# A change to a kernel

A Trainium2 kernel in raw Bass. Each change is traced through the code before it is run; then its result is given, and at the end why.

## The inputs

The reference program's inputs, by name, type and shape:

~~~text
L0_attn_a_x: float32 [8, 256, 128]
L0_attn_a_Wq: float32 [128, 1024]
L0_attn_a_Wk: float32 [128, 1024]
L0_attn_a_Wv: float32 [128, 1024]
L0_attn_a_Wo: float32 [1024, 128]
L0_attn_a_bo: float32 [128]
L0_attn_b_W_in: float32 [772, 128]
L0_attn_b_conv_w: float32 [512, 4]
L0_attn_b_conv_b: float32 [512]
L0_attn_b_dt_bias: float32 [4]
L0_attn_b_A_log: float32 [4]
L0_attn_b_D: float32 [4]
L0_attn_b_norm_w: float32 [256]
L0_attn_b_W_out: float32 [128, 256]
L0_ffn_shared_w1: float32 [512, 128]
L0_ffn_shared_w2: float32 [128, 512]
L0_ffn_experts_w1: float32 [8, 512, 128]
L0_ffn_experts_w2: float32 [8, 128, 512]
L0_ffn_gate_w: float32 [8, 128]
~~~

## The kernel

This version passes the check below. Parts that the changes do not touch are left out, as marked.

~~~python
from contextlib import ExitStack
import numpy as np
import concourse.bass as bass
from concourse import mybir
from concourse.alu_op_type import AluOpType as ALU
F32 = mybir.dt.float32
F32R = mybir.dt.float32r
BF16 = mybir.dt.bfloat16
I32 = mybir.dt.int32
U32 = mybir.dt.uint32
ACT = mybir.ActivationFunctionType
AX = mybir.AxisListType
P = 128
B, N, D = 8, 256, 128
T = B * N // P
TB = N // P
GROUP = 4
GROUPS = T // GROUP
NH = 4
HD = 64
CH = NH * HD
TAPS = 4
CP = 3 * P
XBC = CH + NH
STREAM = 96
H, DH = 16, 64
PAIRS = H // 2
EPS = 1e-5
SCALE = DH ** -0.5
LARGE = 3.0e38
def phase_semaphore(nc, sems, name):
    sems.append(nc.alloc_semaphore(name))
    return sems[-1]
def end_phase(nc, sems):
    nc.clear_and_free_semaphores(sems)
    nc.all_engine_barrier()
    sems.clear()
class Norm:
    def __init__(self, nc, ctx):
        def sb(name, shape):
            return ctx.enter_context(nc.sbuf_tensor(f"norm_{name}", shape, F32))
        self.stats = sb("stats", [P, T, 6])
        self.mv = sb("mv", [P, T, 2])
        self.veps = sb("veps", [P, T])
        self.half = sb("half", [P, T])
        self.rstd = sb("rstd", [P, T])
        self.shift = sb("shift", [P, T])
        self.xn = sb("xn", [P, T, ROW])
        self.ident = sb("ident", [P, P])
    def statistics(self, dve, X, g, mean_ok):
        tiles = range(GROUP * g, GROUP * g + GROUP)
        for t in tiles:
            dve.bn_stats(self.stats[:, t, :], X[:, t, :]).then_inc(mean_ok, 1)
        dve.wait_ge(mean_ok, 2 * GROUP * g + GROUP)
        for t in tiles:
            dve.bn_aggr(self.mv[:, t, :], self.stats[:, t, :]).then_inc(mean_ok, 1)
    def roots(self, pool, g, mean_ok, root_ok):
        s = slice(GROUP * g, GROUP * g + GROUP)
        pool.wait_ge(mean_ok, 2 * GROUP * (g + 1))
        pool.tensor_scalar(self.veps[:, s], self.mv[:, s, 1], EPS, None, ALU.add).then_inc(root_ok, 1)
        pool.wait_ge(root_ok, 3 * g + 1)
        pool.tensor_tensor(self.rstd[:, s], self.veps[:, s], self.half[:, s], ALU.pow).then_inc(root_ok, 1)
        pool.wait_ge(root_ok, 3 * g + 2)
        pool.tensor_tensor(self.shift[:, s], self.mv[:, s, 0], self.rstd[:, s], ALU.mult).then_inc(root_ok, 1)
    def normalise(self, act, X, g, root_ok, neg_ok, xn_ok):
        act.wait_ge(root_ok, 3 * (g + 1))
        s = slice(GROUP * g, GROUP * g + GROUP)
        act.activation(self.shift[:, s], self.shift[:, s], ACT.Copy, scale=-1.0).then_inc(neg_ok, 1)
        act.wait_ge(neg_ok, g + 1)
        for t in range(GROUP * g, GROUP * g + GROUP):
            act.activation(self.xn[:, t, 0:D], X[:, t, :], ACT.Identity, scale=self.rstd[:, t:t + 1],
                           bias=self.shift[:, t:t + 1]).then_inc(xn_ok, 1)
def product(pe, out, lhsT, rhs, start=True, stop=True):
    for i, (a, b) in enumerate(((0, 0), (0, 1), (1, 0))):
        last = pe.matmul(out, lhsT[a], rhs[b], start=start and i == 0, stop=stop and i == 2)
    return last
def attention_steps(behind, jobs, ahead):
    s = []
    for p in range(PAIRS):
# ... lines 80 to 86 left out
        if p == 1 and behind:
            s.append(("project", 0))
        if p >= 1:
            s.append(("turn", p - 1))
# ... lines 91 to 103 left out
    if not jobs:
        return s + [("outT", 6), ("outT", 7), ("project", 1)]
    return s + v[2] + v[3] + ([("xT", 0)] if ahead else [])
def attention_phase(nc, sems, dram, X, w, mixer_w, norm):
    QW = 3 * P
    with ExitStack() as ctx:
        def sb(name, shape, dt=F32):
            return ctx.enter_context(nc.sbuf_tensor(name, shape, dt))
        def sem(name):
            return phase_semaphore(nc, sems, name)
# ... lines 114 to 137 left out
        V = sb("V", [P, TB, H, DH + 1])
        S = sb("S", [P, 4, QW])
        low = sb("low", [P, 4, 2])
        E = sb("E", [P, 4, QW])
        ET = sb("ET", [P, 2, 2, QW])
        rden = sb("rden", [P, 2, 4])
        O = sb("O", [P, TB, H * DH])
        OT = sb("OT", [P, PAIRS, N])
        bank = [ctx.enter_context(nc.psum_tensor(f"bank{i}", [P, 512], F32)) for i in range(8)]
# ... lines 147 to 151 left out
        CLEAR = NSLOT // 3
# ... lines 153 to 166 left out
        consts = sem("consts")
# ... lines 168 to 202 left out
        WEIGHTS = {"wq": wq, "wk": wk, "wv": wv, "w_in": mixer_w["w_in"], "w_taps": mixer_w["w_taps"]}
        def v_part(i):
            return V[:, i // 2, 8 * (i % 2):8 * (i % 2) + 8, 0:DH]
        def rows(run, eng, between=lambda: None):
            run(0, attention_steps(False, True, True))
            with eng.Fori(1, B - 2) as b:
                run(b, attention_steps(True, True, True))
            run(B - 2, attention_steps(True, True, False))
            between()
            run(B - 1, attention_steps(True, False, False))
        with nc.Block() as block:
# ... lines 214 to 238 left out
                def reciprocal_root(b):
                    pool.wait_ge(var_ok, b + 1)
                    pool.tensor_tensor(rstd[:, :], veps[:, :], half[:, :], ALU.pow).then_inc(rstd_ok, 1)
# ... lines 242 to 275 left out
                def add_bo(b):
                    pool.wait_ge(xn_ok, b + 1)
                    Xb = X[:, bass.ds(b * TB, TB), :]
                    pool.tensor_tensor(Xb, Xb, bo[:, :].rearrange("p (a d) -> p a d", a=1).broadcast_to([P, TB, D]),
                                       ALU.add).then_inc(xb_ok, 1)
# ... lines 281 to 283 left out
                def next_reciprocal_root(b):
                    pool.wait_ge(next_var, b + 1)
                    if not (isinstance(b, int) and b == 0):
                        pool.wait_ge(next_xn, b)
                    pool.tensor_tensor(next_rstd[:, :], next_veps[:, :], half[:, :], ALU.pow)\
                        .then_inc(next_root, 1)
# ... lines 290 to 308 left out
            def _(dve):
                def row_stats(b):
                    for t in range(TB):
                        dve.bn_stats(stats[:, t, :], X[:, bass.ds(b * TB + t, 1), :]).then_inc(mean_ok, 1)
                    dve.wait_ge(mean_ok, b * 4 + 2)
                    dve.sem_inc(passed, 1)
                    for t in range(TB):
                        dve.bn_aggr(mv[:, t, :], stats[:, t, :]).then_inc(mean_ok, 1)
                    dve.wait_ge(mean_ok, b * 4 + 4)
                    dve.tensor_scalar(veps[:, :], mv[:, :, 1], EPS, None, ALU.add).then_inc(var_ok, 1)
                def row_norm(b):
                    dve.wait_ge(rstd_ok, b + 1)
                    if not (isinstance(b, int) and b == 0):
                        dve.wait_ge(xT_ps, b)
                    for t in range(TB):
                        last = dve.tensor_scalar(xn[:, t, :], X[:, bass.ds(b * TB + t, 1), :],
                                                 mv[:, t, 0:1], rstd[:, t:t + 1], ALU.subtract, ALU.mult)
                    last.then_inc(xn_ok, 1)
                def stats_after(b):
                    dve.wait_ge(x_ok, b + 1)
                    dve.sem_inc(passed, 1)
                    for t in range(TB):
                        dve.bn_stats(next_stats[:, t, :], X[:, bass.ds(b * TB + t, 1), :]).then_inc(next_mean, 1)
                    dve.wait_ge(next_mean, b * 4 + 2)
                    dve.sem_inc(passed, 1)
                    for t in range(TB):
                        dve.bn_aggr(next_mv[:, t, :], next_stats[:, t, :]).then_inc(next_mean, 1)
                    dve.wait_ge(next_mean, b * 4 + 4)
                    dve.tensor_scalar(next_veps[:, :], next_mv[:, :, 1], EPS, None, ALU.add).then_inc(next_var, 1)
                def norm_after(b):
                    dve.wait_ge(next_root, b + 1)
                    for t in range(TB):
                        last = dve.tensor_scalar(norm.xn[:, bass.ds(b * TB + t, 1), 0:D],
                                                 X[:, bass.ds(b * TB + t, 1), :], next_mv[:, t, 0:1],
                                                 next_rstd[:, t:t + 1], ALU.subtract, ALU.mult)
                    last.then_inc(next_xn, 1)
                def xT_left(b):
                    dve.wait_ge(xT_ok, b + 1)
                    dve.tensor_tensor(xT[:, 1, :], side[:, 0:N], xT[:, 0, :], ALU.subtract).then_inc(xT_rest, 1)
                def k_out(b, p, ps):
                    dve.wait_ge(k_ps, b * PAIRS + p + 1)
                    dve.tensor_copy(kT[:, p, :], ps[:, 0:N]).then_inc(k_ok, 1)
                def v_out(b, i):
                    if i % 2:
                        dve.wait_ge(v_ps, b * 4 + i + 1)
                        dve.tensor_copy(v_part(i), v_bank[i][:, :].rearrange("p (h d) -> p h d", d=DH))\
                           .then_inc(v_odd, 1)
                def run(b, steps):
                    for step, p in steps:
# ... lines 358 to 396 left out
                        elif step == "norm":
                            row_norm(b + 2)
                        elif step == "project":
                            r = b - 1 + p
                            dve.wait_ge(y_ps, r + 1)
# ... lines 402 to 411 left out
                def weights_left(i, name):
                    dve.wait_ge(lead_ok, i + 1)
                    parts = WEIGHTS[name]
                    dve.tensor_tensor(parts[:, 1, :], w_raw[:, i % 2, 0:parts.shape[2]], parts[:, 0, :],
                                      ALU.subtract).then_inc(rest_ok, 1)
# ... lines 417 to 439 left out
                def q_out(b, p, ps):
                    act.wait_ge(q_ps, b * PAIRS + p + 1)
                    act.activation(qT[:, p, :], ps[:, 0:N], ACT.Copy).then_inc(q_ok, 1)
                def v_out(b, i):
                    if i % 2 == 0:
                        act.wait_ge(v_ps, b * 4 + i + 1)
                        act.activation(v_part(i), v_bank[i][:, :].rearrange("p (h d) -> p h d", d=DH), ACT.Copy)\
                           .then_inc(v_even, 1)
                def xT_out(b):
                    act.wait_ge(xT_ps, b + 1)
                    act.activation(xT[:, 0, :], side[:, 0:N], ACT.Copy).then_inc(xT_ok, 1)
                def weights_lead(i, name):
                    act.wait_ge(*((taps_raw, 1) if name == "w_taps" else (w_in[name], 16)))
                    parts = WEIGHTS[name]
                    act.activation(parts[:, 0, :], w_raw[:, i % 2, 0:parts.shape[2]], ACT.Copy)\
                       .then_inc(lead_ok, 1)
# ... lines 456 to 496 left out
            def _(pe):
                def parts(x, start, width):
                    return [x[:, i, start:start + width] for i in range(2)]
                def transposes_x(b):
                    pe.wait_ge(xn_ok, b + 1)
                    for t in range(TB):
                        last = pe.transpose(side[:, P * t:P * t + P], xn[:, t, :], ident[:, :])
                    last.then_inc(xT_ps, 1)
                def q_chunk(b, p, ps):
                    product(pe, ps[:, 0:N], parts(wq, P * p, P), parts(xT, 0, N)).then_inc(q_ps, 1)
                def k_chunk(b, p, ps):
                    product(pe, ps[:, 0:N], parts(wk, P * p, P), parts(xT, 0, N)).then_inc(k_ps, 1)
                def v_quarter(b, i):
                    product(pe, v_bank[i][:, :], parts(xT, P * (i // 2), P), parts(wv, 512 * (i % 2), 512))\
                        .then_inc(v_ps, 1)
                def run(b, steps):
                    behind = ("project", 0) in steps
                    jobs = ("v", 0) in steps
                    ahead = ("xT", 0) in steps
                    for step, p in steps:
# ... lines 517 to 587 left out
                        elif step == "v":
# ... lines 589 to 594 left out
                            v_quarter(b + 1, p)
                        elif step == "project":
                            r = b - 1 + p
                            pe.wait_ge(outT_ok, r * PAIRS + PAIRS)
# ... lines 599 to 626 left out
E_N = 8
HID = 512
HC = HID // P
NSLOT = 2 * B * N // P + E_N - 1
LAYERS = 2
ROW = D + 2
RESULTS = 2 * T * P
def slot_steps(eng, step, end):
    for j in range(7):
        step(j, j)
    with eng.Fori(0, 7) as i:
        for u in range(7, 11):
            step(i * 4 + u, u)
    for j in range(35, end):
        step(j, j)
def uses_before(j, n):
    return (j - n % 4) * 4
def ffn_phase(nc, sems, dram, X, w, norm, layer, out=None):
    with ExitStack() as ctx:
        def sb(name, shape, dt=F32):
            return ctx.enter_context(nc.sbuf_tensor(f"f{layer}_{name}", shape, dt))
        def sem(name):
            return phase_semaphore(nc, sems, f"f{layer}_{name}")
# ... lines 650 to 654 left out
        prior = sb("prior", [P, E_N])
# ... lines 656 to 661 left out
        L = sb("L", [P, T, E_N])
# ... lines 663 to 681 left out
        after = sb("after", [1, NSLOT, E_N])
# ... lines 683 to 692 left out
        Y = sb("Y", [P, T, 2, D])
        bank = [ctx.enter_context(nc.psum_tensor(f"f{layer}_bank{i}", [P, 512], F32)) for i in range(8)]
        consts = sem("consts")
# ... lines 696 to 731 left out
        J = NSLOT
        def add_results(eng, g, s, done):
            eng.wait_ge(so_ok, GROUPS)
            eng.wait_ge(back[g], 16)
            for k in range(2):
                eng.tensor_tensor(X[:, s, :], X[:, s, :], Y[:, s, k, :], ALU.add).then_inc(done, 1)
                eng.wait_ge(done, 2 * g + k + 1)
# ... lines 739 to 741 left out
                def load(j, n):
                    sp.dma_start(xg[:, n % 4, :], slots[bass.ds(j * P, P), :]).then_inc(xg_in[n % 4], 16)
                def step(j, n):
                    if n + 4 < J:
                        sp.wait_ge(tag_ok, j + 1)
                        load(j + 4, n)
# ... lines 748 to 789 left out
                def step(j, n):
                    pool.wait_ge(y_ok, j + 1)
                    pool.sem_inc(passed, 1)
                    pool.indirect_dma_start(
                        results, bass.IndirectOffsetOnAxis(ap=to[:, n % 4:n % 4 + 1].bitcast(U32), axis=0),
                        yo[:, n % 4, :], None).then_inc(y_out[n % 4], 16)
# ... lines 796 to 805 left out
                def chain(instruction):
                    nonlocal n
                    n += 1
                    instruction.then_inc(stat, 1)
                    dve.wait_ge(stat, n)
                def over_experts(x):
                    return x.rearrange("p (t a) -> p t a", a=1).broadcast_to([P, T, E_N])
# ... lines 813 to 864 left out
                def weights(j, n):
                    start = dve.value_load(tile_w[0:1, bass.ds(j, 1)], min_val=0, max_val=(E_N - 1) * HID)
                    if n >= 2:
                        dve.wait_ge(h_ps, j - 1)
                    dve.tensor_copy(up[:, n % 2, :], w["e1"][:, bass.ds(start, HID)]).then_inc(up_ok, 1)
                def turn_x(j, n):
                    dve.wait_ge(xt_ps, j + 1)
                    dve.tensor_copy(xgT[:, n % 2, :], bank[n % 2][:, 0:P]).then_inc(xt_ok, 1)
                def step(j, n):
                    if n + 1 < J:
                        weights(j + 1, n + 1)
                        turn_x(j + 1, n + 1)
                    if n >= 1:
                        m = (n - 1) % 4
                        if n >= 5:
                            dve.wait_ge(y_out[m], uses_before(j - 1, n - 1))
                        dve.tensor_copy(to[:, m:m + 1], xg[:, m, D:D + 1])
                        dve.tensor_copy(gate[:, m:m + 1], xg[:, m, D + 1:D + 2]).then_inc(tag_ok, 1)
# ... lines 883 to 907 left out
                def step(j, n):
                    if n < J:
                        act.wait_ge(h_ps, j + 1)
                        if n >= 2:
                            act.wait_ge(y_ps, j - 1)
                        act.activation(hT[:, n % 2, :], bank[2 + n % 2][:, :], ACT.Silu).then_inc(h_ok, 1)
                    if n >= 1:
                        act.wait_ge(tag_ok, j)
                        act.wait_ge(y_ps, j)
                        act.activation(yo[:, (n - 1) % 4, :], bank[4 + (n - 1) % 2][:, 0:D], ACT.Copy,
                                       scale=gate[:, (n - 1) % 4:(n - 1) % 4 + 1]).then_inc(y_ok, 1)
# ... lines 919 to 924 left out
                def logits(g):
                    pe.wait_ge(xT_ok, g + 1)
                    for t in range(GROUP):
                        c = P * (GROUP * g + t)
                        last = pe.matmul(bank[4 + g][:, STREAM * t:STREAM * t + STREAM], xT[:, c:c + P],
                                         w["gate"][:, :].rearrange("p (a e) -> p a e", a=1)
                                         .broadcast_to([P, STREAM // E_N, E_N]), start=True, stop=True)
                    last.then_inc(logit_ps, 1)
                def hidden(g):
                    for c in range(HC):
                        if g >= 1:
                            pe.wait_ge(sh_ok, (g - 1) * HC + c + 1)
                        pe.matmul(bank[c][:, :], w["s1"][:, P * c:P * c + P],
                                  xT[:, g * GROUP * P:(g + 1) * GROUP * P], start=True, stop=True)\
                          .then_inc(sh_ps, 1)
                def shared_out(g):
                    pe.wait_ge(sh_ok, (g + 1) * HC)
                    if g >= 1:
                        pe.wait_ge(so_ok, g)
                    for t in range(GROUP):
                        for c in range(HC):
                            last = pe.matmul(bank[6][:, D * t:D * t + D], hT_s[:, g % 2, c, P * t:P * t + P],
                                             w["s2"][:, D * c:D * c + D], start=(c == 0), stop=(c == HC - 1))
                    last.then_inc(so_ps, 1)
# ... lines 949 to 969 left out
                def turn_x(j, n):
                    pe.wait_ge(xg_in[n % 4], uses_before(j, n) + 16)
                    if n >= 2:
                        pe.wait_ge(xt_ok, j - 1)
                    pe.transpose(bank[n % 2][:, 0:P], xg[:, n % 4, 0:D], ident[:, :]).then_inc(xt_ps, 1)
# ... lines 975 to 1002 left out
def mixer_phase(nc, sems, dram, X, mixer_w, norm):
    ROWS = 2
    G = B // ROWS
    GT = ROWS * TB
    BLK = 3
    with ExitStack() as ctx:
        def sb(name, shape, dt=F32):
            return ctx.enter_context(nc.sbuf_tensor(f"m_{name}", shape, dt))
        def sem(name):
            return phase_semaphore(nc, sems, f"m_{name}")
# ... lines 1013 to 1020 left out
        PAD = 4
# ... lines 1022 to 1041 left out
        U = sb("U", [P, ROWS, TAPS - 1 + N])
# ... lines 1043 to 1055 left out
        bank = [ctx.enter_context(nc.psum_tensor(f"m_bank{i}", [P, 512], F32)) for i in range(8)]
# ... lines 1057 to 1059 left out
        consts = sem("consts")
# ... lines 1061 to 1083 left out
        z_ok = sem("z_ok")
        xbc_ps = sem("xbc_ps")
        tap_ok = sem("tap_ok")
        conv = sem("conv")
# ... lines 1088 to 1108 left out
        with nc.Block() as block:
# ... lines 1110 to 1123 left out
                                 .broadcast_to([P, r, P])).then_inc(spread_rest if g else spread_in, 16)
            @block.gpsimd
            def _(pool):
                pool.memset(upto[:, :], 1.0).then_inc(consts, 1)
                pool.memset(mask[:, :, :], 1.0).then_inc(consts, 1)
                pool.memset(U[:, :, 0:TAPS - 1], 0.0).then_inc(consts, 1)
                pool.memset(xT[:, :, :, 0:PAD].bitcast(F32), 0.0).then_inc(consts, 1)
                pool.wait_ge(consts, 4)
                for tri in (upto[:, :], mask[:, 0, :], mask[:, 2, :]):
                    pool.affine_select(out=tri, in_=tri, compare_op=ALU.is_ge, fill=0.0,
                                       base=0, pattern=[[1, P]], channel_multiplier=-1).then_inc(consts, 1)
                def over(x, n):
                    return x.rearrange("p (h a) -> p h a", a=1).broadcast_to([P, NH, n])
                def far_exponents(g):
                    pool.wait_ge(end_ok, 2 if g else 1)
                    if g >= 2:
                        pool.wait_ge(y_ps, (g - 1) * ROWS)
                    s = g % 2
                    for q in range(ROWS):
                        near = (g * GT + q * TB) * NH
                        far = near + NH
                        pool.tensor_tensor(decay[:, s, q, 1, :, :], spread[:, far:far + NH, :],
                                           over(to_end[:, near:near + NH], P), ALU.add).then_inc(far_ok, 1)
                def skip(g):
                    pool.wait_ge(xs_ok, 2 * (g + 1))
                    if g >= 1:
                        pool.wait_ge(y1_ok, g * ROWS)
                    for t in range(GT):
                        last = pool.tensor_tensor(xskip[:, t, :].rearrange("p (h d) -> p h d", h=NH),
                                                  xs[:, t, :].rearrange("p (h d) -> p h d", h=NH),
                                                  over(d_skip[:, :], HD), ALU.mult)
                    last.then_inc(skip_ok, 1)
                def mean_square(g):
                    pool.wait_ge(msq_ok, g + 1)
                    if g >= 1:
                        pool.wait_ge(x_ok, g * GT)
                    pool.tensor_tensor(yr[:, :], msq[:, :], norm.half[:, 0:GT], ALU.pow).then_inc(yr_ok, 1)
                pool.wait_ge(p_in, 48)
                far_exponents(0)
                for g in range(G):
                    skip(g)
                    if g + 1 < G:
                        far_exponents(g + 1)
                    if g >= 1:
                        mean_square(g - 1)
                        norm.roots(pool, g - 1, mean_ok, root_ok)
                mean_square(G - 1)
                norm.roots(pool, G - 1, mean_ok, root_ok)
            @block.vector
            def _(dve):
                n = 0
                def chain(instruction):
                    nonlocal n
                    n += 1
                    instruction.then_inc(stat, 1)
                    dve.wait_ge(stat, n)
                def every(x):
                    return x.rearrange("p (a h) -> p a h", a=1).broadcast_to([P, T, NH])
                for g in range(GROUPS):
                    dve.wait_ge(xT_ok, g + 1)
                    dve.tensor_tensor(xT[:, 1, 2 * g:2 * g + 2, PAD:], bank[g][:, :].rearrange("p (r l) -> p r l", l=N),
                                      xT[:, 0, 2 * g:2 * g + 2, PAD:], ALU.subtract).then_inc(xT_rest, 1)
                dve.wait_ge(p_in, 48)
                for t in range(T):
                    dve.wait_ge(z_ok, t + 1)
                    dve.tensor_tensor(raw[:, t, :], z_bank[t % 8][:, CH:XBC], dt_bias[:, :], ALU.add)\
                       .then_inc(raw_in, 1)
                dve.wait_ge(raw_in, T)
                chain(dve.tensor_scalar(mag[:, :, :], raw[:, :, :], -1.0, None, ALU.mult))
                dve.tensor_tensor(mag[:, :, :], raw[:, :, :], mag[:, :, :], ALU.max).then_inc(raw_ok, 1)
                dve.wait_ge(small_ok, 2)
                dve.tensor_scalar(onep[:, :, :], small[:, :, :], 1.0, None, ALU.add).then_inc(onep_ok, 1)
                dve.wait_ge(onep_ok, 1)
                chain(dve.tensor_scalar(step_[:, :, :], onep[:, :, :], -1.0, None, ALU.add))
                chain(dve.tensor_scalar(tiny[:, :, :], step_[:, :, :], 0.0, None, ALU.is_equal))
                chain(dve.tensor_tensor(inv[:, :, :], step_[:, :, :], tiny[:, :, :], ALU.add))
                chain(dve.reciprocal(inv[:, :, :], inv[:, :, :]))
                chain(dve.tensor_tensor(inv[:, :, :], inv[:, :, :], small[:, :, :], ALU.mult))
                chain(dve.tensor_tensor(tiny[:, :, :], tiny[:, :, :], small[:, :, :], ALU.mult))
                chain(dve.scalar_tensor_tensor(out=tiny[:, :, :], in0=raw[:, :, :], scalar=0.0, in1=tiny[:, :, :],
                                               op0=ALU.max, op1=ALU.add))
                dve.wait_ge(log_ok, 1)
                chain(dve.tensor_tensor(inv[:, :, :], inv[:, :, :], log1[:, :, :], ALU.mult))
                chain(dve.tensor_tensor(dt[:, :, :], inv[:, :, :], tiny[:, :, :], ALU.add))
                chain(dve.tensor_scalar(a_neg[:, :], a_neg[:, :], -1.0, None, ALU.mult))
                dve.tensor_tensor(dA[:, :].rearrange("p (t h) -> p t h", h=NH), dt[:, :, :], every(a_neg[:, :]),
                                  ALU.mult).then_inc(dA_ok, 1)
                dve.wait_ge(cum_ps, 1)
                dve.tensor_copy(cum[:, :], bank[5][:, 0:T * NH]).then_inc(cum_ok, 1)
                dve.wait_ge(rows_ps, 1)
                dve.tensor_copy(cum_rows[:, :], bank[6][0:T * NH, 0:P]).then_inc(rows_ok, 1)
                def convolve(g):
                    dve.wait_ge(tap_ok, g * 2 + 2)
                    a = acc[:, :].rearrange("p (r l) -> p r l", r=ROWS)
                    for k in range(TAPS - 1):
                        dve.scalar_tensor_tensor(out=a, in0=U[:, :, k:k + N], scalar=conv_w[:, 0, k:k + 1],
                                                 in1=a, op0=ALU.mult, op1=ALU.add).then_inc(conv, 1)
                        dve.wait_ge(conv, g * (TAPS - 1) + k + 1)
                def ends(c0, c1):
                    dve.tensor_tensor(to_end[:, c0:c1], spread[:, c0:c1, P - 1], cum[:, c0:c1], ALU.subtract)\
                       .then_inc(end_ok, 1)
                def near_exponents(g):
                    if g >= 2:
                        dve.wait_ge(y_ps, (g - 1) * ROWS)
                    for q in range(ROWS):
                        for u in range(TB):
                            for h in range(NH):
                                c = (g * GT + q * TB + u) * NH + h
                                last = dve.tensor_scalar(decay[:, g % 2, q, 2 * u, h, :], spread[:, c, :],
                                                         cum[:, c:c + 1], 0.0, ALU.subtract, ALU.min)
                        last.then_inc(near_ok, 1)
                def times_dt(g):
                    for q in range(ROWS):
                        dve.wait_ge(x_ps, g * ROWS + q + 1)
                        for u in range(TB):
                            t = q * TB + u
                            last = dve.tensor_tensor(
                                xdt[:, t, :].rearrange("p (h d) -> p h d", h=NH),
                                bank[q][:, CH * u:CH * u + CH].rearrange("p (h d) -> p h d", h=NH),
                                dt[:, g * GT + t, :].rearrange("p (h a) -> p h a", a=1).broadcast_to([P, NH, HD]),
                                ALU.mult)
                        last.then_inc(xdt_ok, 1)
                def products(g):
                    for q in range(ROWS):
                        i = g * ROWS + q
                        dve.wait_ge(cb_ps, i + 1)
                        dve.tensor_tensor(cb[:, q, :, :], bank[2 + q][:, 0:BLK * P].rearrange("p (k l) -> p k l", k=BLK),
                                          mask[:, :, :], ALU.mult).then_inc(cb_ok, 1)
                    for q in range(ROWS):
                        i = g * ROWS + q
                        dve.wait_ge(cb_ok, i + 1)
                        dve.wait_ge(decay_ok, i + 1)
                        M = decay[:, g % 2, q, :, :, :]
                        dve.tensor_tensor(M, M, cb[:, q, :, :].rearrange("p k (a l) -> p k a l", a=1)
                                          .broadcast_to([P, BLK, NH, P]), ALU.mult).then_inc(m_ok, 1)
                def gated(g):
                    dve.wait_ge(skip_ok, g + 1)
                    if g >= 1:
                        dve.wait_ge(ssq_ok, g * GT)
                    for q in range(ROWS):
                        i = g * ROWS + q
                        dve.wait_ge(y_ps, i + 1)
                        yq = y[:, q * TB:q * TB + TB, :].rearrange("p t c -> p (t c)")
                        dve.tensor_tensor(yq, bank[4 + q][:, :],
                                          xskip[:, q * TB:q * TB + TB, :].rearrange("p t c -> p (t c)"), ALU.add)\
                           .then_inc(y1_ok, 1)
                        dve.wait_ge(y1_ok, i + 1)
                        dve.tensor_tensor(yq, yq, z[:, g * GT + q * TB:g * GT + q * TB + TB, :]
                                          .rearrange("p t c -> p (t c)"), ALU.mult).then_inc(yg_ok, 1)
                def mean_squares(g):
                    dve.wait_ge(ssq_ok, (g + 1) * GT)
                    dve.tensor_scalar(msq[:, :], ssq[:, :], 1.0 / CH, EPS, ALU.mult, ALU.add).then_inc(msq_ok, 1)
                def residual(g):
                    dve.wait_ge(yr_ok, g + 1)
                    dve.wait_ge(o_ps, g + 1)
                    for t in range(GT):
                        Xt = X[:, g * GT + t, :]
                        dve.scalar_tensor_tensor(out=Xt, in0=bank[6][:, D * t:D * t + D], scalar=yr[:, t:t + 1],
                                                 in1=Xt, op0=ALU.mult, op1=ALU.add).then_inc(x_ok, 1)
                    dve.wait_ge(x_ok, (g + 1) * GT)
                dve.wait_ge(w_ok, 64)
                convolve(0)
                dve.wait_ge(spread_in, 16)
                ends(0, GT * NH)
                near_exponents(0)
                for g in range(G):
                    times_dt(g)
                    products(g)
                    if g >= 1:
                        mean_squares(g - 1)
                    if g == 0:
                        dve.wait_ge(spread_rest, 16 * (G - 1))
                        ends(GT * NH, T * NH)
                    if g + 1 < G:
                        convolve(g + 1)
                    if g >= 1:
                        residual(g - 1)
                        norm.statistics(dve, X, g - 1, mean_ok)
                    if g + 1 < G:
                        near_exponents(g + 1)
                    gated(g)
                mean_squares(G - 1)
                residual(G - 1)
                norm.statistics(dve, X, G - 1, mean_ok)
            @block.scalar
            def _(act):
                for g in range(GROUPS):
                    act.wait_ge(xT_ps, g + 1)
                    act.activation(xT[:, 0, 2 * g:2 * g + 2, PAD:], bank[g][:, :].rearrange("p (r l) -> p r l", l=N),
                                   ACT.Copy).then_inc(xT_ok, 1)
                for t in range(T):
                    act.wait_ge(z_ps, t + 1)
                    act.activation(z[:, t, :], z_bank[t % 8][:, 0:CH], ACT.Silu).then_inc(z_ok, 1)
                act.wait_ge(p_in, 48)
                act.activation(a_neg[:, :], a_log[:, :], ACT.Exp).then_inc(small_ok, 1)
                act.wait_ge(raw_ok, 1)
                act.activation(small[:, :, :], mag[:, :, :], ACT.Exp, scale=-1.0).then_inc(small_ok, 1)
                act.wait_ge(onep_ok, 1)
                act.activation(log1[:, :, :], onep[:, :, :], ACT.Ln).then_inc(log_ok, 1)
                def taps(g):
                    act.wait_ge(xbc_ps, g * 4 + 1)
                    act.activation(U[:, :, TAPS - 1:TAPS - 1 + N], bank[0][:, :].rearrange("p (r l) -> p r l", r=ROWS),
                                   ACT.Copy).then_inc(tap_ok, 1)
                    act.activation(acc[:, :], bank[0][:, :], ACT.Identity, bias=conv_b[:, 0:1],
                                   scale=conv_w[:, 0, TAPS - 1:TAPS]).then_inc(tap_ok, 1)
                def silu(g):
                    act.wait_ge(conv, (g + 1) * (TAPS - 1))
                    act.activation(xbc[:, 0, :], acc[:, :], ACT.Silu).then_inc(xbc_ok, 1)
                    for c in range(1, 4):
                        act.wait_ge(xbc_ps, g * 4 + c + 1)
                        act.activation(xbc[:, c, :], bank[(0, 1, 2, 7)[c]][:, :], ACT.Silu,
                                       bias=conv_b[:, c:c + 1]).then_inc(xbc_ok, 1)
                def decays(g):
                    for q in range(ROWS):
                        act.wait_ge(far_ok, g * ROWS + q + 1)
                        act.wait_ge(near_ok, g * ROWS + q + 1)
                        d = decay[:, g % 2, q, :, :, :]
                        act.activation(d, d, ACT.Exp).then_inc(decay_ok, 1)
                def copy_x(g):
                    if g >= 1:
                        act.wait_ge(skip_ok, g)
                    for q in range(ROWS):
                        act.wait_ge(xdt_ok, g * ROWS + q + 1)
                        act.activation(xs[:, q * TB:q * TB + TB, :], bank[q][:, :].rearrange("p (t c) -> p t c", t=TB),
                                       ACT.Copy).then_inc(xs_ok, 1)
                def square(g):
                    if g >= 1:
                        act.wait_ge(msq_ok, g)
                    for t in range(GT):
                        act.wait_ge(yg_ok, g * ROWS + t // TB + 1)
                        act.activation(squares[:, t, :], y[:, t, :], ACT.Square, accum_out=ssq[:, t:t + 1])\
                           .then_inc(ssq_ok, 1)
                def turned_y(g):
                    for k in range(2):
                        act.wait_ge(yT_ps, g * 2 + k + 1)
                        act.activation(yT[:, k, :], bank[4 + k][:, :], ACT.Copy, scale=norm_w[:, k:k + 1])\
                           .then_inc(yT_ok, 1)
                act.wait_ge(w_ok, 64)
                taps(0)
                silu(0)
                decays(0)
                for g in range(G):
                    copy_x(g)
                    if g >= 1:
                        square(g - 1)
                        turned_y(g - 1)
                    if g + 1 < G:
                        taps(g + 1)
                        silu(g + 1)
                        decays(g + 1)
                    if 1 <= g < G - 1:
                        norm.normalise(act, X, g - 1, root_ok, neg_ok, xn_ok)
                square(G - 1)
                turned_y(G - 1)
                for g in range(G - 2, G):
                    norm.normalise(act, X, g, root_ok, neg_ok, xn_ok)
            @block.tensor
            def _(pe):
                def gate_and_dt(g):
                    pe.wait_ge(xT_rest, g + 1)
                    for t in range(GROUP * g, GROUP * g + GROUP):
                        if 4 <= t < 8:
                            pe.wait_ge(xT_rest, t - 3)
                        elif t >= 8:
                            pe.wait_ge(z_ok, t - 7)
                            pe.wait_ge(raw_in, t - 7)
                        c = PAD + P * (t % TB)
                        product(pe, z_bank[t % 8][:, 0:XBC], [xT[:, i, t // TB, c:c + P] for i in range(2)],
                                [w_in[:, i, 0:XBC] for i in range(2)]).then_inc(z_ps, 1)
                for g in range(GROUPS):
                    for t in range(GROUP):
                        last = pe.transpose(bank[g][:, P * t:P * t + P], norm.xn[:, GROUP * g + t, 0:D], ident[:, :])
                    last.then_inc(xT_ps, 1)
                for g in range(GROUPS):
                    gate_and_dt(g)
                def tokens(g, late):
                    return [xT[:, i, ROWS * g:ROWS * g + ROWS, PAD - late:PAD - late + N] for i in range(2)]
                def project_first(g):
                    product(pe, bank[0][:, :], [w_in[:, i, XBC:XBC + P] for i in range(2)], tokens(g, 0))\
                        .then_inc(xbc_ps, 1)
                def project_rest(g):
                    for c in range(1, 4):
                        for k in range(TAPS):
                            j = CP * k + P * (c - 1)
                            last = product(pe, bank[(0, 1, 2, 7)[c]][:, :], [w_taps[:, i, j:j + P] for i in range(2)],
                                           tokens(g, TAPS - 1 - k), start=(k == 0), stop=(k == TAPS - 1))
                        last.then_inc(xbc_ps, 1)
                pe.wait_ge(z_ok, T)
                pe.wait_ge(raw_in, T)
                project_first(0)
                pe.wait_ge(consts, 7)
                pe.wait_ge(dA_ok, 1)
                pe.matmul(bank[5][:, 0:T * NH], upto[:, :], dA[:, :], start=True, stop=True).then_inc(cum_ps, 1)
                pe.wait_ge(cum_ok, 1)
                pe.transpose(bank[6][0:T * NH, 0:P], cum[:, :], ident[:, :]).then_inc(rows_ps, 1)
                project_rest(0)
                def turn_x(g):
                    pe.wait_ge(xbc_ok, g * 4 + 4)
                    for q in range(ROWS):
                        for u in range(TB):
                            for k in range(2):
                                last = pe.transpose(bank[q][:, CH * u + P * k:CH * u + P * k + P],
                                                    xbc[:, k, P * (q * TB + u):P * (q * TB + u) + P], ident[:, :])
                        last.then_inc(x_ps, 1)
                def scores(g):
                    for q in range(ROWS):
                        s = N * q
                        pe.matmul(bank[2 + q][:, 0:N], xbc[:, 2, s:s + P], xbc[:, 3, s:s + N], start=True, stop=True)
                        pe.matmul(bank[2 + q][:, N:N + P], xbc[:, 2, s + P:s + N], xbc[:, 3, s + P:s + N],
                                  start=True, stop=True).then_inc(cb_ps, 1)
                def values(g):
                    for q in range(ROWS):
                        pe.wait_ge(m_ok, g * ROWS + q + 1)
                        for u in range(TB):
                            for h in range(NH):
                                for s in range(u + 1):
                                    last = pe.matmul(bank[4 + q][:, CH * u + HD * h:CH * u + HD * h + HD],
                                                     decay[:, g % 2, q, u + s, h, :],
                                                     xdt[:, q * TB + s, HD * h:HD * h + HD],
                                                     start=(s == 0), stop=(s == u))
                        last.then_inc(y_ps, 1)
                def turn_y(g):
                    pe.wait_ge(yg_ok, g * ROWS + ROWS)
                    for k in range(2):
                        for t in range(GT):
                            last = pe.transpose(bank[4 + k][:, P * t:P * t + P], y[:, t, P * k:P * k + P], ident[:, :])
                        last.then_inc(yT_ps, 1)
                def project_out(g):
                    pe.wait_ge(yT_ok, g * 2 + 2)
                    if g >= 1:
                        pe.wait_ge(x_ok, g * GT)
                    for t in range(GT):
                        for k in range(2):
                            last = pe.matmul(bank[6][:, D * t:D * t + D], yT[:, k, P * t:P * t + P], w_out[:, k, :],
                                             start=(k == 0), stop=(k == 1))
                    last.then_inc(o_ps, 1)
                pe.wait_ge(rows_ok, 1)
                for g in range(G):
                    turn_x(g)
                    scores(g)
                    if g >= 1:
                        turn_y(g - 1)
                    if g + 1 < G:
                        pe.wait_ge(xs_ok, g * 2 + 2)
                        project_first(g + 1)
                    if g >= 1:
                        project_out(g - 1)
                    if g + 1 < G:
                        pe.wait_ge(cb_ok, g * ROWS + 2)
                        project_rest(g + 1)
                    pe.wait_ge(xdt_ok, g * ROWS + ROWS)
                    values(g)
                turn_y(G - 1)
                project_out(G - 1)
W_SHAPES = {"s1": [P, HID], "s2": [P, HC * D], "e1": [P, E_N * HID], "e2": [P, E_N * HC * D], "gate": [P, E_N]}
def hybrid_kernel(nc, dram, out, phases="afmf"):
    dram = dict(dram)
    for layer in range(LAYERS):
        dram[f"slots{layer}"] = nc.dram_tensor(f"slots{layer}", [NSLOT * P, ROW], F32).ap()
        dram[f"results{layer}"] = nc.dram_tensor(f"results{layer}", [RESULTS + NSLOT * P, D], F32).ap()
    dram["cum_rows"] = nc.dram_tensor("cum_rows", [T * NH, P], F32).ap()
    with ExitStack() as ctx:
        X = ctx.enter_context(nc.sbuf_tensor("X", [P, T, D], F32))
        w = {n: ctx.enter_context(nc.sbuf_tensor(f"w_{n}", s, F32)) for n, s in W_SHAPES.items()}
        mixer_w = {n: ctx.enter_context(nc.sbuf_tensor(f"mixer_{n}", [P, 2, k], F32R))
                   for n, k in (("w_in", XBC + 2 * CH), ("w_taps", TAPS * CP))}
        norm = Norm(nc, ctx)
        layer = 0
        sems = []
        for i, phase in enumerate(phases):
            if phase == "a":
                attention_phase(nc, sems, dram, X, w, mixer_w, norm)
            elif phase == "f":
                ffn_phase(nc, sems, dram, X, w, norm, layer, out if i == len(phases) - 1 else None)
                layer += 1
            elif phase == "m":
                mixer_phase(nc, sems, dram, X, mixer_w, norm)
            end_phase(nc, sems)
        if phases[-1] != "f":
            with nc.semaphore("stored") as stored, nc.Block() as block:
                @block.sync
                def _(sp):
                    sp.dma_start(out.rearrange("(t p) d -> p t d", p=P), X[:, :, :]).then_inc(stored, 16)
                    sp.wait_ge(stored, 16)
def laid_out(i):
    c = np.ascontiguousarray
    a, b, f = (lambda n, k=k: np.asarray(i[k + n]) for k in ("L0_attn_a_", "L0_attn_b_", "L0_ffn_"))
    return {
        "x": c(a("x").reshape(B * N, D)), "wq": c(a("Wq")), "wk": c(a("Wk")), "wv": c(a("Wv")),
        "wo": c(a("Wo").reshape(PAIRS, P, D).transpose(1, 0, 2).reshape(P, PAIRS * D)), "bo": c(a("bo")),
        "s1": c(f("shared_w1").T),
        "s2": c(f("shared_w2").reshape(D, HC, P).transpose(2, 1, 0).reshape(P, HC * D)),
        "e1": c(f("experts_w1").transpose(2, 0, 1).reshape(D, E_N * HID)),
        "e2": c(f("experts_w2").reshape(E_N, D, HC, P).transpose(3, 0, 2, 1).reshape(P, E_N * HC * D)),
        "gate": c(f("gate_w").T),
        "w_in": c(b("W_in")[[*range(CH), *range(3 * CH, 3 * CH + NH), *range(CH, 3 * CH)]].T), "conv_w": c(b("conv_w").reshape(4, P, 4).transpose(1, 0, 2)),
        "conv_rows": c(b("conv_w")[P:].T).reshape(1, TAPS * CP),
        "conv_b": c(b("conv_b").reshape(4, P).T), "dt_bias": c(b("dt_bias").reshape(1, 4)),
        "a_log": c(b("A_log").reshape(1, 4)), "d_skip": c(b("D").reshape(1, 4)),
        "norm_w": c(b("norm_w").reshape(2, P).T),
        "w_out": c(b("W_out").T.reshape(2, P, D).transpose(1, 0, 2)),
    }
def kernel(**inputs):
    import concourse.bacc as bacc
    from concourse.bass_utils import run_bass_kernel_spmd
    nc = bacc.Bacc("TRN2", target_bir_lowering=False, num_devices=1)
    arrays = {f"in_{n}": a for n, a in laid_out(inputs).items()}
    dram = {n[3:]: nc.dram_tensor(n, list(a.shape), F32, kind="ExternalInput").ap() for n, a in arrays.items()}
    out = nc.dram_tensor("out_x", [B * N, D], F32, kind="ExternalOutput").ap()
    hybrid_kernel(nc, dram, out)
    result = run_bass_kernel_spmd(nc, [arrays], core_ids=[0])
    return result.results[0]["out_x"].reshape(B, N, D)
~~~

## The check

Each version is built for the chip and then run in the instruction-level simulator with its race detector on. The run must end, and the outputs must be finite and agree with the reference within bounds. A version can fail by a data race, a semaphore race, a deadlock, NaN or inf, wrong values, a read of memory that it has not written, or a refusal by the build. The simulator fills memory that was never written with NaN and refuses most reads of bytes that still belong to an earlier tile.

## Change 1, to the kernel above

~~~diff
--- before.py
+++ after.py
@@ -1321,7 +1321,7 @@
                 act.wait_ge(onep_ok, 1)
                 act.activation(log1[:, :, :], onep[:, :, :], ACT.Ln).then_inc(log_ok, 1)
                 def taps(g):
-                    act.wait_ge(xbc_ps, g * 4 + 1)
+                    act.wait_ge(xbc_ps, g * 4 + 2)
                     act.activation(U[:, :, TAPS - 1:TAPS - 1 + N], bank[0][:, :].rearrange("p (r l) -> p r l", r=ROWS),
                                    ACT.Copy).then_inc(tap_ok, 1)
                     act.activation(acc[:, :], bank[0][:, :], ACT.Identity, bias=conv_b[:, 0:1],
@@ -1330,7 +1330,7 @@
                     act.wait_ge(conv, (g + 1) * (TAPS - 1))
                     act.activation(xbc[:, 0, :], acc[:, :], ACT.Silu).then_inc(xbc_ok, 1)
                     for c in range(1, 4):
-                        act.wait_ge(xbc_ps, g * 4 + c + 1)
+                        act.wait_ge(xbc_ps, g * 4 + (3, 4, 1)[c - 1])
                         act.activation(xbc[:, c, :], bank[(0, 1, 2, 7)[c]][:, :], ACT.Silu,
                                        bias=conv_b[:, c:c + 1]).then_inc(xbc_ok, 1)
                 def decays(g):
@@ -1401,8 +1401,8 @@
                 def project_first(g):
                     product(pe, bank[0][:, :], [w_in[:, i, XBC:XBC + P] for i in range(2)], tokens(g, 0))\
                         .then_inc(xbc_ps, 1)
-                def project_rest(g):
-                    for c in range(1, 4):
+                def project(g, chunks):
+                    for c in chunks:
                         for k in range(TAPS):
                             j = CP * k + P * (c - 1)
                             last = product(pe, bank[(0, 1, 2, 7)[c]][:, :], [w_taps[:, i, j:j + P] for i in range(2)],
@@ -1410,13 +1410,14 @@
                         last.then_inc(xbc_ps, 1)
                 pe.wait_ge(z_ok, T)
                 pe.wait_ge(raw_in, T)
+                pe.wait_ge(consts, 7)
+                project(0, (3,))
                 project_first(0)
-                pe.wait_ge(consts, 7)
                 pe.wait_ge(dA_ok, 1)
                 pe.matmul(bank[5][:, 0:T * NH], upto[:, :], dA[:, :], start=True, stop=True).then_inc(cum_ps, 1)
                 pe.wait_ge(cum_ok, 1)
                 pe.transpose(bank[6][0:T * NH, 0:P], cum[:, :], ident[:, :]).then_inc(rows_ps, 1)
-                project_rest(0)
+                project(0, (1, 2))
                 def turn_x(g):
                     pe.wait_ge(xbc_ok, g * 4 + 4)
                     for q in range(ROWS):
@@ -1461,6 +1462,8 @@
                 for g in range(G):
                     turn_x(g)
                     scores(g)
+                    if g + 1 < G:
+                        project(g + 1, (3,))
                     if g >= 1:
                         turn_y(g - 1)
                     if g + 1 < G:
@@ -1470,7 +1473,7 @@
                         project_out(g - 1)
                     if g + 1 < G:
                         pe.wait_ge(cb_ok, g * ROWS + 2)
-                        project_rest(g + 1)
+                        project(g + 1, (1, 2))
                     pe.wait_ge(xdt_ok, g * ROWS + ROWS)
                     values(g)
                 turn_y(G - 1)
~~~

### Trace

**Step 1. The hunks, in order.**
- `taps`: wait on `xbc_ps` goes from `g * 4 + 1` to `g * 4 + 2`; it guards the ScalarE reads of `bank[0]`.
- `silu`: the wait for chunks 1, 2, 3 becomes `g * 4 + (3, 4, 1)[c - 1]`; banks 1, 2, 7 and `xbc[:, 1..3, :]`.
- `project_rest(g)` becomes `project(g, chunks)`; body otherwise the same.
- TensorE start: `consts` wait moves up, `project(0, (3,))` goes in before `project_first(0)`, and the later call becomes `project(0, (1, 2))`.
- Loop: `project(g + 1, (3,))` goes in after `scores(g)`, writing bank 7.
- Loop: `project_rest(g + 1)` becomes `project(g + 1, (1, 2))`.

No shape, tile or semaphore is added.

**Step 2. Do the new wait numbers match the new increment order?** Each chunk ends with one `.then_inc(xbc_ps, 1)`.
- g=0: chunk 3 gives 1, chunk 0 gives 2, chunk 1 gives 3, chunk 2 gives 4.
- Group 1, issued in trip g=0: chunk 3 gives 5, `project_first(1)` gives 6, chunks 1 and 2 give 7 and 8.
- Group 3, issued in trip g=2: 13, 14, 15, 16. Trip g=3 issues none, since `g + 1 < G` fails with G=4.

ScalarE waits: `taps(0)` 2, c=1 waits 3, c=2 waits 4, c=3 waits 1. For g=3 they are 14, 15, 16, 13. Each value names the chunk whose bank is read: (0,1,2,7). All increments come from TensorE, whose matmuls complete in program order according to the Trainium skill's TensorE page, so a value cannot be reached by a different chunk. The c=3 wait comes after a wait for a larger value and passes at once, with chunk 3 already complete. The counts agree.

**Step 3. First trip: is everything that chunk 3 reads written when it now runs first?** `tokens(0, TAPS - 1 - k)` gives late = 3, 2, 1, 0, so columns from `PAD - 3` = 1 are read. Columns 0 to 3 come from `pool.memset(xT[:, :, :, 0:PAD]...)`, one of four memsets counted on `consts`; three `affine_select` follow, making 7. The wait `pe.wait_ge(consts, 7)` now stands before `project(0, (3,))`, so the padding is covered. In the old order `project_first` needed no padding, which is why the wait could stand after it.

The token columns: part 0 is written by ScalarE (`xT_ok`), part 1 by VectorE after `dve.wait_ge(xT_ok, g + 1)`, counted on `xT_rest`. `gate_and_dt(g)` waits `xT_rest, g + 1` for all four groups before this code, so TensorE has seen both. `w_taps` is a tensor held outside the phases, filled through `WEIGHTS` in the attention phase; `end_phase` puts an all-engine barrier between. `j = CP * k + P * (c - 1)` for c=3, k=3 is 1152 + 256 = 1408, and 1408 + 128 = 1536 = `TAPS * CP`. In bounds.

**Step 4. Is bank 7 free at the first write?** The bank was possibly one of the `z_bank` set, whose definition is left out. Each `z_bank` is read by ScalarE (`z_ok`) and VectorE (`raw_in`). TensorE passes `z_ok, T` and `raw_in, T` before `project(0, (3,))`. Whatever the permutation, all readers have finished. Closed.

**Step 5. Bank 7 in the loop.** Question: can `project(g + 1, (3,))` overwrite bank 7 while `silu(g)` still reads chunk 3? The old place was after the `cb_ok` wait; the new one is earlier. Trip g=0: `turn_x(0)` begins with `pe.wait_ge(xbc_ok, 4)`. `silu(0)` increments `xbc_ok` for chunk 0, then c=1, 2, 3, so the fourth is exactly the instruction that reads `bank[7]`. Trip g=2: wait for 12, met by the c=3 read of group 2. No printed loop code names bank 7 elsewhere: turns use 0 and 1, scores 2 and 3, values and turned y 4 and 5, output 6. So `xbc_ok` closes it, with no bank shared with a reader.

Accumulation: k=0 passes `start=True`, so the first of 12 products clears bank 7's bits and the remaining 11 add. The group runs unbroken; other banks' starts clear only their own bank.

**Step 6. Does ScalarE now overwrite `xbc` too early?** `scores(g)` reads `xbc[:, 2]` and `xbc[:, 3]`. The c=3 wait of `silu(g + 1)` alone names only chunk 3, which follows `scores(g)` on TensorE; in-order completion already puts the scores before it. Besides, ScalarE has passed the waits for chunks 1 and 2, issued after `pe.wait_ge(cb_ok, g * ROWS + 2)`. `xbc[:, 0]` is written after `conv`, which needs `taps(g + 1)`, whose wait `(g + 1) * 4 + 2` follows `project_first(g + 1)` and hence `turn_x(g)`. Had `taps` kept `+ 1`, it would have read bank 0 after chunk 3 only; the hunk raised it. No early overwrite.

**Step 7. Banks 0, 1 and 2 in the loop.** `pe.wait_ge(xs_ok, g * 2 + 2)` still precedes `project_first(g + 1)`, and `xs_ok` follows `xdt_ok` per q, so ScalarE's and VectorE's reads of banks 0 and 1 are done. Bank 2 still has the `cb_ok` wait before chunk 2. The split leaves both guards in place.

**Step 8. Can a cycle form?** The moved `consts` wait depends only on GpSimd's opening instructions, which wait only on `consts` itself. `taps(0)` now needs two TensorE products, both before `pe.wait_ge(dA_ok, 1)`. ScalarE performs the `Exp` and `Ln` that VectorE needs for `dA` before it reaches `taps(0)`. VectorE copies `cum` and `cum_rows` before `convolve(0)`, so TensorE goes on to chunks 1 and 2 without needing ScalarE's taps. In trip g the added chunk has no wait. ScalarE does `copy_x(g)`, then `square(g - 1)`, `turned_y(g - 1)`, then `taps(g + 1)`; TensorE does `turn_y(g - 1)` before `project_first(g + 1)`, so `yT_ps` arrives first. VectorE's `times_dt(g)` needs only `x_ps`. Last trip: no chunk, no unmet wait.

**Step 9. Build.** Both calls of `project_rest` are replaced; `project` is defined before its first call, its chunks are tuples, and operands keep dtype, shape and bank size (512 fp32).

**Step 10. Weighing.** No fault was met. The riskiest new access is the earlier write of `bank[7]` after `scores(g)`; `pe.wait_ge(xbc_ok, g * 4 + 4)` in `turn_x(g)` closes it. The reordered counter is matched by `g * 4 + 2` and `(3, 4, 1)`. The forecast is that the version passes.

Verdict before the run: it passes the check (chance of passing: 95 in 100).

### Result

The version passed the check.

## Why change 1 passed

A near version failed with a data race:

~~~text
RaceCondition: Single-core race (core 0)
READ(m_xT) without proper synchronization with prior op WRITE(m_xT) which is Pool instruction #172, but this READ is only synchronized with Pool instructions through #168.
Prior Instruction I-5184 :  PL Memset out=[dt.float32@m_xT_set:[[4160, 128], [260, 16], [1, 4]]] mode=Const constant=0  update:S[m_consts]++1
Current Instruction I-5919 :  PE Matmult wait:S[m_raw_in]>=16 out=[dt.float32@m_bank7_set:[[512, 128], [1, 512]]] in=[dt.float32r@m_xT_set+1:[[4160, 128], [260, 2], [1, 256]], dt.float32r@mixer_w_taps_set+256:[[3072, 128], [1, 128]]] start_tensor_calc=True stop_tensor_calc=False tile_size=(128, 128) tile_position=(0, 0) 
~~~

From that version to this one:

~~~diff
--- before.py
+++ after.py
@@ -1411,7 +1411,7 @@
                 pe.wait_ge(z_ok, T)
                 pe.wait_ge(raw_in, T)
+                pe.wait_ge(consts, 7)
                 project(0, (3,))
                 project_first(0)
-                pe.wait_ge(consts, 7)
                 pe.wait_ge(dA_ok, 1)
                 pe.matmul(bank[5][:, 0:T * NH], upto[:, :], dA[:, :], start=True, stop=True).then_inc(cum_ps, 1)
~~~

The easiest place to break was the start of the TensorE stream. `project(0, (3,))` is now the first product there to use late tokens: `tokens(0, TAPS - 1 - k)` with k=0 gives late = 3, so its columns start at `PAD - 3` = 1 and include padding columns 1 to 3. Only GpSimd's `pool.memset(xT[:, :, :, 0:PAD].bitcast(F32), 0.0)` writes those, and TensorE learns of it only through `consts`. `xT_rest` orders the token columns, and `z_ok` and `raw_in` the reads of the `z_bank` banks; none of them orders this memset. `pe.wait_ge(consts, 7)` now stands before the call; seven counts all four memsets and three `affine_select`.

The near version left that wait after `project_first(0)`. Its message pairs Memset I-5184 on `m_xT` (columns 0 to 3 of each row) with Matmult I-5919, which writes `m_bank7`, reads `m_xT_set+1` and carries only the wait on `m_raw_in`. That is chunk 3, tap 0. The rule, from the code and the message: a read of what another engine wrote needs a semaphore wait that covers that write, directly or through an engine that has waited for it, or an all-engine barrier between the two.

The reordered counter also holds: chunks increment `xbc_ps` in the order 3, 0, 1, 2, and ScalarE waits `g * 4 + 2` for bank 0 and offsets 3, 4, 1 for banks 1, 2, 7.

On a chip. No chip run of this version is shown, and a pass in the simulator leaves that open.

The trace in hindsight. The forecast was right. Step 3 decided it: it found columns from `PAD - 3` = 1, the memset behind them and the moved `consts` wait; the near run confirms exactly that risk.

Recounted: `xbc_ps` 1 to 4, 5 to 8 and 13 to 16; `j` = 1152 + 256 = 1408, ending at 1536; `xbc_ok` 4 and 12. All stand. Step 6's early-overwrite doubt closes, since scores precede every group g+1 product on TensorE.

Step 4 rests on the left-out `z_bank` definition but closes for any arrangement; the `w_taps` filling in step 3 rests partly on left-out lines. The pass settles both for the simulator only.

To carry over. When a product is moved earlier on TensorE, list every writer of its operands, padding columns included, and check that a wait or barrier covering each one stands before the new place; waits on the token data do not cover a memset by another engine.
